# A change to a kernel

A Trainium2 kernel in raw Bass. Each change is traced through the code before it is run; then its result is given, and at the end why.

## The inputs

From the reference program:

~~~python
kernel_name = 'mk_gnn_ffn_d1_gnn_r16_d39c63'
~~~

The reference program's inputs, by name, type and shape:

~~~text
x: float32 [6250, 256]
src: int32 [100000]
dst: int32 [100000]
L0_gnn_W: float32 [256, 256]
L0_gnn_att_src: float32 [8, 32]
L0_gnn_att_dst: float32 [8, 32]
L0_gnn_bias: float32 [256]
L0_gnn_W_res: float32 [256, 256]
L0_gnn_ln1_g: float32 [256]
L0_gnn_ln1_b: float32 [256]
L0_gnn_ln2_g: float32 [256]
L0_gnn_ln2_b: float32 [256]
L0_gnn_ffn_w1: float32 [256, 1024]
L0_gnn_ffn_b1: float32 [1024]
L0_gnn_ffn_w2: float32 [1024, 256]
L0_gnn_ffn_b2: float32 [256]
L0_ffn_Wr: float32 [256, 8]
L0_ffn_br: float32 [8]
L0_ffn_ln_g: float32 [8, 256]
L0_ffn_ln_b: float32 [8, 256]
L0_ffn_W1: float32 [8, 256, 1024]
L0_ffn_b1: float32 [8, 1024]
L0_ffn_W2: float32 [8, 1024, 256]
L0_ffn_b2: float32 [8, 256]
~~~

## The kernel

This version passes the check below. Parts that the changes do not touch are left out, as marked.

~~~python
from contextlib import ExitStack
import concourse.bass as bass
from concourse import mybir
F32 = mybir.dt.float32
I32 = mybir.dt.int32
BF16 = mybir.dt.bfloat16
U32 = mybir.dt.uint32
F32R = mybir.dt.float32r
ALU = mybir.AluOpType
ACT = mybir.ActivationFunctionType
AX = mybir.AxisListType
P = 128
# ... lines 13 to 15 left out
def build(nc, x, src, dst, gW, att_src, att_dst, g_bias, gW_res, ln1_g, ln1_b, ln2_g, ln2_b,
          f_w1, f_b1, f_w2, f_b2, Wr, br, ln_g, ln_b, W1, b1, W2, b2, out):
    N, D = x.shape
    HEADS, HD = att_src.shape
    HID = f_w1.shape[1]
    E = Wr.shape[1]
    KC = D // P
    MC = HID // P
# ... lines 24 to 26 left out
    NEB = dst.shape[0] // EB
    WIN = NT + 1
    GS = 8
    NG = -(-(NEB + NT - 1) // GS)
    NSTEP = NG * GS
    NK = -(-NSTEP // P)
# ... lines 33 to 38 left out
    SLOT = 2 * P
    NS = (2 * N + E * (SLOT - 1)) // SLOT
    CAP = -(-N // SLOT) * SLOT + SLOT
    XROW = D + 1 + E
    SQ = 32
    assert SLOT // SQ * KC * SQ == 2 * D
    NGB = 4
    ctx = ExitStack()
    with ctx:
        pe, dve, act, pool, sp = nc.tensor, nc.vector, nc.scalar, nc.gpsimd, nc.sync
        def sem(name):
            return ctx.enter_context(nc.semaphore(name))
        def dram(name, shape, dt=F32):
            return nc.dram_tensor(name, shape, dt, kind="Internal").ap()
# ... lines 53 to 57 left out
            return tensor[:, offset:offset + size].rearrange(
                f"p ({' '.join(names)}) -> p {' '.join(names)}", **{n: d for n, d in zip(names, shape)})
        def tiles_of(b):
            return min(4, NT - 4 * b)
        def rows_of(b):
            return slice(4 * b * P, (4 * b + tiles_of(b)) * P)
        node_table = dram("node_table", [NT * P, ROW])
        residual = dram("residual", [NT * P, D])
        turned = dram("turned", [NT, P, D])
        step_new = dram("step_new", [NK * P, EB])
        step_last = dram("step_last", [NK * P, EB])
        expert_rows = dram("expert_rows", [E * CAP + SLOT, XROW])
        step_win = dram("step_win", [NK * P, 1], I32)
        WSZ = KC * HID
        PIECE = 512
        NPIECE = 2 * WSZ // PIECE
        split_w = dram("split_w", [E + 1, 2, 2, P, WSZ])
        bank = [ctx.enter_context(nc.psum_tensor(f"bank{i}", [P, 512], F32)) for i in range(8)]
        def keep(name, shape, dt=F32):
            return ctx.enter_context(nc.sbuf_tensor(name, shape, dt))
        ident = keep("ident", [P, P])
        iota_row = keep("iota_row", [P, P])
        iota16 = keep("iota16", [P, P], BF16)
        ident16 = keep("ident16", [P, P], BF16)
# ... lines 82 to 91 left out
        pos = keep("pos", [P, 2, 4, 2], I32)
        slot_number = keep("slot_number", [1, NS], I32)
        fill_id = keep("fill_id", [P, 2], I32)
# ... lines 95 to 97 left out
        def sb1(name, shape, dt=F32):
            return early.enter_context(nc.sbuf_tensor(name, shape, dt))
        OH0 = NGB * GT * ROW
        OT0 = OH0 + 2 * GT * P
        edge_mem = sb1("edge_mem", [P, OT0 + 2 * GT * P])
# ... lines 103 to 120 left out
        src_col = sb1("src_col", [P, NK * P, 2], I32)
        dst_col = sb1("dst_col", [P, NK * P, 2])
        last_col = sb1("last_col", [P, NK * P, 2])
        win_row = sb1("win_row", [1, NSTEP], I32)
        win_delta = sb1("win_delta", [1, NG, GS], I32)
        win_word = sb1("win_word", [1, NG], I32)
        g1 = sb1("g1", [P, 2, KC])
        node_sum = [[sb1(f"node_{name}{i}", shape) for name, shape in (("stats", [P, 4, 6]), ("mv", [P, 4, 2]), ("root", [P, 4]))]
                    for i in range(2)]
        Wres = sb1("Wres", [P, KC, D])
        bias_row = sb1("bias_row", [1, D])
        xn_in, res_out = [[sb1(f"{n}{i}", [P, D]) for i in range(2)] for n in ("xn_in", "res_out")]
        PB0 = OH0
        first = part(PB0, NEB).bitcast(I32)
        first_w = part(PB0 + 400, NEB)
        iota_b = part(PB0 + 800, 400).bitcast(I32)
        le = part(PB0 + 1200, NEB)
        rows_i = part(PB0 + 1600, NK, EB).bitcast(I32)
        rows_s = part(PB0 + 1600 + NK * EB, NK, EB)
        rows_d = part(PB0 + 1600 + 2 * NK * EB, NK, EB + 2)
        rows_n = part(PB0 + 1600 + 3 * NK * EB + 16, NK, EB)
        assert PB0 + 1600 + 4 * NK * EB + 16 <= OT0 + 2 * GT * P
        src_f = rows_i[:, :, :].bitcast(F32)
        count = sb1("count", [P, 4 * 5])
        kf, tf, wf = count[:, 0:NK], count[:, NK:2 * NK], count[:, 2 * NK:3 * NK]
        kcol = sb1("kcol", [P, NK], I32)
        tk_i = sb1("tk_i", [P, NK], I32)
        wk_i = sb1("wk_i", [P, NK], I32)
        iota_i = part(OT0 + 2 * GT * P - P, P).bitcast(I32)
        seg_new = [sb1(f"seg_new{i}", [HEADS * GS, EB]) for i in range(2)]
        seg_last = [sb1(f"seg_last{i}", [HEADS * GS, EB]) for i in range(2)]
        seg_max = sb1("seg_max", [HEADS * GS, EB])
        asrc = sb1("asrc", [P, 2, GS, HEADS])
        cand = sb1("cand", [P, 3, 2, GS, HEADS + 1], BF16)
        cand_rest = sb1("cand_rest", [P, 2, GS, HEADS])
        old = sb1("old", [P, GS, 2 * HEADS])
        newm = sb1("newm", [P, GS, HEADS])
        nodeval = sb1("nodeval", [P, GS, 2 * HEADS])
        parts = sb1("parts", [P, 3, GS, 2 * HEADS], BF16)
        rest = sb1("rest", [P, GS, 2 * HEADS])
        shift0 = sb1("shift0", [P, GS, HEADS])
        absent = sb1("absent", [P, GS])
        exponent = sb1("exponent", [P, GT + GS, HEADS])
        score, scale_arg = exponent[:, 0:GT, :], exponent[:, GT:GT + GS, :]
        piece_full = [sb1(f"piece_full{i}", [P, PIECE]) for i in range(2)]
        piece_hi, piece_lo = ([sb1(f"piece_{n}{i}", [P, PIECE], F32R) for i in range(2)] for n in ("hi", "lo"))
# ... lines 167 to 178 left out
        slot_i = sb4("slot_i", [1, 3, NS], I32)
        fill_at = sb4("fill_at", [1, E], I32)
        filling = sb4("filling", [P, 2, XROW])
        middle = ExitStack()
        def sb2(name, shape, dt=F32):
            return middle.enter_context(nc.sbuf_tensor(name, shape, dt))
# ... lines 185 to 217 left out
        ids = sb2("ids", [P, NT], I32)
# ... lines 219 to 223 left out
        def sb3(name, shape, dt=F32):
            return late.enter_context(nc.sbuf_tensor(name, shape, dt))
        NTB = 6
        eround = sb3("expert_rounded", [P, 8 * WSZ + 4 * MC * SLOT + 4 * KC * SLOT], F32R)
# ... lines 228 to 230 left out
        ehid_hi, ehid_lo = [[cut(eround, o + (2 * s_ + i) * MC * SLOT, MC, SLOT) for i in range(2)] for s_ in range(2)]
        o += 4 * MC * SLOT
        xin_hi, xin_lo = [[cut(eround, o + (2 * s_ + i) * KC * SLOT, KC, SLOT) for i in range(2)] for s_ in range(2)]
        b2_b = cut(win_mem, 0, E, D)
        expert_mem = sb3("expert_mem", [P, 6 * XROW + 6 * D + 4 * SLOT + 2 * KC * SLOT])
        xin = [cut(expert_mem, i * 2 * XROW, SLOT // SQ, KC * SQ) for i in range(3)]
        xmeta = [cut(expert_mem, i * 2 * XROW + 2 * D, 2, 1 + E) for i in range(3)]
        o = 6 * XROW
        yout = [cut(expert_mem, o + i * 2 * D, 2, D) for i in range(3)]
        o += 6 * D
        ehid_full = [cut(expert_mem, o + i * 2 * SLOT, 2, SLOT) for i in range(2)]
        o += 4 * SLOT
        xin_full = cut(expert_mem, o, KC, SLOT)
        o += KC * SLOT
        xin_turned = cut(expert_mem, o, SLOT // SQ, KC, SQ)
        slot_tok, slot_gate = sb3("slot_tok", [P, NTB, 2], I32), sb3("slot_gate", [P, NTB, 2])
        par = [sb3(f"par{i}", [P, 2 * KC + MC]) for i in range(3)]
        late.close()
        const_loaded, small_loaded = sem("const_loaded"), sem("small_loaded")
        pool_const, dve_const, dve_step, act_step, pool_step = (
            sem(n) for n in ("pool_const", "dve_const", "dve_step", "act_step", "pool_step"))
        x_loaded = [sem(f"x_loaded{i}") for i in range(3)]
        win_set = sem("win_set")
        tail_cleared = sem("tail_cleared")
        stats_ready, root_ready, normed = sem("stats_ready"), sem("root_ready"), sem("normed")
        x_turned, xnT_ready = sem("x_turned"), sem("xnT_ready")
        h_made, h_kept, table_written = sem("h_made"), sem("h_kept"), sem("table_written")
        turned_stored = [sem(f"turned_stored{i}") for i in range(2)]
        res_consts, res_made, res_kept = sem("res_consts"), sem("res_made"), sem("res_kept")
        xn_loaded, residual_written = [[sem(f"{n}{i}") for i in range(2)] for n in ("xn_loaded", "residual_written")]
        prep_loaded, steps_located, win_stored = sem("prep_loaded"), sem("steps_located"), sem("win_stored")
        firsts_ready, firsts_spread, counted_steps = sem("firsts_ready"), sem("firsts_spread"), sem("counted_steps")
        rows_gathered, new_ready, last_ready = sem("rows_gathered"), sem("new_ready"), sem("last_ready")
        steps_stored = sem("steps_stored")
        cols_turned, cols_copied, src_as_float = sem("cols_turned"), sem("cols_copied"), sem("src_as_float")
        gathered = [sem(f"gathered{i}") for i in range(NGB)]
        seg_loaded = [sem(f"seg_loaded{i}") for i in range(2)]
        oh_ready, oh_turned, oht_ready, oh_wide = sem("oh_ready"), sem("oh_turned"), sem("oht_ready"), sem("oh_wide")
        asrc_ready, asrc_turned = sem("asrc_ready"), sem("asrc_turned")
        scanned, masked = sem("scanned"), sem("masked")
        cand_turned, cand_high, cand_left, cand_middle, cand_split = (
            sem(n) for n in ("cand_turned", "cand_high", "cand_left", "cand_middle", "cand_split"))
        maxima_made, maxima_read = sem("maxima_made"), sem("maxima_read")
# ... lines 274 to 280 left out
        def nodes_sp():
# ... lines 282 to 287 left out
            with nc.allow_non_contiguous_dma(reason="a few small vectors, one element per partition"):
# ... lines 289 to 329 left out
        def step(ins):
            ins.then_inc(dve_step, 1)
            dve_steps[0] += 1
            return dve_steps[0]
        def stats_of(srcs, which):
# ... lines 335 to 342 left out
            return dve.tensor_scalar(mv[:, 0:n, 1], mv[:, 0:n, 1], EPS, None, ALU.add)
        def normalize(j, to, xt, which):
            _, mv, rstd = norm_bufs[which]
            return dve.tensor_scalar(to, xt, mv[:, j, 0:1], rstd[:, j:j + 1], ALU.subtract, ALU.mult)
# ... lines 347 to 349 left out
        def nodes_dve():
# ... lines 351 to 354 left out
            dve.tensor_copy(ident16[:, :], ident[:, :]).then_inc(dve_const, 1)
# ... lines 356 to 373 left out
        def attention_columns():
            dve.wait_ge(const_loaded, 16 * n_const)
            for k in range(KC):
                for s in range(2):
                    t = step(dve.tensor_tensor(att_tmp, Wc[:, k, 0:D], att[:, s, :], ALU.mult))
                    dve.wait_ge(dve_step, t)
                    last = k == KC - 1 and s == 1
                    ins = dve.tensor_reduce(Wc[:, k, D + s * HEADS:D + (s + 1) * HEADS],
                                            att_tmp.rearrange("p (h d) -> p h d", d=HD), AX.X, ALU.add)
# ... lines 383 to 387 left out
        def node_stats(b):
# ... lines 389 to 397 left out
            dve.tensor_scalar(mv[:, 0:n, 1], mv[:, 0:n, 1], 1.0 + EPS, EPS * EPS, ALU.mult, ALU.add).then_inc(stats_ready, 1)
        def node_norm(b):
            _, mv, root = node_sum[b % 2]
            dve.wait_ge(root_ready, b + 1)
            for j in range(tiles_of(b)):
                xt = xs[b % 3][:, j, :]
                ins = dve.tensor_scalar(xt, xt, mv[:, j, 0:1], root[:, j:j + 1], ALU.subtract, ALU.mult)
            ins.then_inc(normed, 1)
        def nodes_pool():
            pool.memset(ident[:, :], 0.0).then_inc(pool_const, 1)
# ... lines 408 to 410 left out
            pool.affine_select(out=ident[:, :], in_=ident[:, :], compare_op=ALU.not_equal,
# ... lines 412 to 425 left out
        def nodes_pe():
            pe.wait_ge(pool_const, 7)
            for i in range(NB + 2):
                if 1 <= i <= NB:
                    b = i - 1
                    pe.wait_ge(normed, b + 1)
                    for k in range(KC):
                        if b >= 1:
                            pe.wait_ge(xnT_ready, KC * (b - 1) + k + 1)
                        for j in range(tiles_of(b)):
                            ins = pe.transpose(bank[k][:, j * P:(j + 1) * P], xs[b % 3][:, j, k * P:(k + 1) * P], ident[:, :])
                        ins.then_inc(x_turned, 1)
                prep_pe(i)
                if i >= 2:
# ... lines 440 to 442 left out
                    for j in range(tiles_of(b)):
# ... lines 444 to 446 left out
                        for k in range(KC):
                            ins = pe.matmul(bank[2 + w % 3][:, 0:D + 2 * HEADS], xnT[b % 2][:, k, j * P:(j + 1) * P],
                                            Wc[:, k, :], start=(k == 0), stop=(k == KC - 1))
                        ins.then_inc(h_made, 1)
        def nodes_act():
            for i in range(NB + 2):
                if 1 <= i <= NB:
# ... lines 454 to 459 left out
                    for k in range(KC):
                        act.wait_ge(x_turned, KC * b + k + 1)
                        act.activation(xnT[b % 2][:, k, 0:n * P], bank[k][:, 0:n * P], ACT.Identity,
                                       scale=g1[:, 0, k:k + 1], bias=g1[:, 1, k:k + 1]).then_inc(xnT_ready, 1)
                if i >= 2:
                    b = i - 2
                    act.wait_ge(win_set, 2)
                    for j in range(tiles_of(b)):
                        w = 4 * b + j
                        act.wait_ge(h_made, w + 1)
                        act.copy(win[:, w, 0:AGG].rearrange("p (h c) -> p h c", c=HC)[:, :, 0:HD],
                                 bank[2 + w % 3][:, 0:D].rearrange("p (h d) -> p h d", d=HD))
                        act.copy(win[:, w, AGG:WROW], bank[2 + w % 3][:, D:D + 2 * HEADS]).then_inc(h_kept, 1)
        dst_rows = dst.rearrange("(b e) -> b e", e=EB)
        src_rows = src.rearrange("(b e) -> b e", e=EB)
        COLS = (7, 8, 10)
        GATHER_AT = (3, 4)
        def prep_sp(i):
            if i == 0:
                with nc.allow_non_contiguous_dma(reason="one element per edge block"):
                    sp.dma_start(first[0:1, :], dst_rows[:, 0:1].rearrange("b o -> o b")).then_inc(prep_loaded, 16)
            if i == 2:
                with nc.allow_non_contiguous_dma(reason="one element per step"):
                    sp.wait_ge(steps_located, 2)
                    sp.dma_start(step_win.rearrange("(c p) o -> p (c o)", p=P), wk_i[:, :]).then_inc(win_stored, 16)
            if i == 6:
                with nc.allow_non_contiguous_dma(reason="one element per step"):
                    sp.wait_ge(win_stored, 16)
                    sp.dma_start(win_row[:, :], step_win[0:NSTEP, :].rearrange("k o -> o k")).then_inc(prep_loaded, 16)
                sp.wait_ge(new_ready, 1)
                sp.dma_start(step_new.rearrange("(c p) e -> p c e", p=P), rows_n).then_inc(steps_stored, 16)
            if i == 9:
                sp.wait_ge(last_ready, 1)
                sp.dma_start(step_last.rearrange("(c p) e -> p c e", p=P), rows_n).then_inc(steps_stored, 16)
        def prep_pool(i):
            if i == 0:
                pool.iota(iota_b[0:1, 0:NEB], pattern=[[1, NEB]], base=0, channel_multiplier=0).then_inc(pool_const, 1)
                pool.iota(kcol[:, :], pattern=[[P, NK]], base=0, channel_multiplier=1).then_inc(pool_const, 1)
            if i in GATHER_AT:
                pool.wait_ge(steps_located, 1)
                half = -(-NK // 2)
                for c in (range(half), range(half, NK))[GATHER_AT.index(i)]:
                    at = bass.IndirectOffsetOnAxis(ap=tk_i[:, c:c + 1], axis=0)
                    pool.indirect_dma_start(rows_i[:, c, :], None, dst_rows, at).then_inc(rows_gathered, 16)
                    pool.indirect_dma_start(rows_s[:, c, :].bitcast(I32), None, src_rows, at).then_inc(rows_gathered, 16)
        def prep_pe(i):
            if i == 0:
                pe.wait_ge(firsts_ready, 1)
                pe.wait_ge(pool_const, 7)
                pe.matmul(bank[7][:, 0:NEB], ones[0:1, :], first_w[0:1, :], start=True, stop=True).then_inc(firsts_spread, 1)
            if i in COLS:
                if i == COLS[2]:
                    pe.wait_ge(last_ready, 1)
                else:
                    pe.wait_ge(src_as_float, 1)
                for q in range(NK * 2):
                    c, j, at = q // 2, q % 2, 2 * NK * COLS.index(i) + q
                    if at >= 2:
                        pe.wait_ge(cols_copied, at - 1)
                    source = (src_f[:, c, j * P:(j + 1) * P], rows_d[:, c, 1 + j * P:1 + (j + 1) * P],
                              rows_n[:, c, j * P:(j + 1) * P])[COLS.index(i)]
                    pe.transpose(bank[5 + q % 2][:, 0:P], source, ident[:, :]).then_inc(cols_turned, 1)
        def prep_dve(i):
            if i == 0:
                dve.wait_ge(prep_loaded, 16)
                dve.wait_ge(pool_const, 9)
                t = step(dve.tensor_single_scalar(first[0:1, :], first[0:1, :], 7, ALU.arith_shift_right))
                dve.wait_ge(dve_step, t)
                t = step(dve.tensor_scalar(first_w[0:1, :], first[0:1, :], float(NT - 1), None, ALU.min))
                dve.wait_ge(dve_step, t)
                t = step(dve.memset(first_w[0:1, 0:1], 0.0))
                dve.wait_ge(dve_step, t)
                dve.tensor_tensor(first_w[0:1, :], first_w[0:1, :], iota_b[0:1, 0:NEB], ALU.add).then_inc(firsts_ready, 1)
            if i == 1:
                t = step(dve.tensor_copy(kf, kcol[:, :]))
                dve.wait_ge(dve_step, t)
                dve.wait_ge(firsts_spread, 1)
                for c in range(NK):
                    t = step(dve.tensor_scalar(le, bank[7][:, 0:NEB], kf[:, c:c + 1], None, ALU.is_le))
                    dve.wait_ge(dve_step, t)
                    ins = dve.tensor_reduce(tf[:, c:c + 1], le, AX.X, ALU.add)
                    if c < NK - 1:
                        t = step(ins)
                        dve.wait_ge(dve_step, t)
                    else:
                        ins.then_inc(counted_steps, 1)
                        dve.wait_ge(counted_steps, 1)
            if i == 2:
                t = step(dve.tensor_scalar(tf, tf, -1.0, None, ALU.add))
                dve.wait_ge(dve_step, t)
                dve.tensor_copy(tk_i[:, :], tf).then_inc(steps_located, 1)
                t = step(dve.tensor_tensor(wf, kf, tf, ALU.subtract))
                dve.wait_ge(dve_step, t)
                dve.tensor_copy(wk_i[:, :], wf).then_inc(steps_located, 1)
                t = step(dve.tensor_scalar(kf, wf, float(P), None, ALU.mult))
                dve.wait_ge(dve_step, t)
            if i == 9:
                wr = win_row[:, :].rearrange("o (g k) -> o g k", k=GS)
                dve.wait_ge(prep_loaded, 32)
                t = step(dve.tensor_tensor(win_delta[:, :, 1:GS], wr[:, :, 1:GS], wr[:, :, 0:1].to_broadcast([1, NG, GS - 1]), ALU.subtract))
                t = step(dve.tensor_copy(win_word[:, :], wr[:, :, 0]))
                dve.wait_ge(dve_step, t)
                for k in range(1, GS):
                    t = step(dve.tensor_single_scalar(win_delta[:, :, k], win_delta[:, :, k], 3 + 3 * k, ALU.logical_shift_left))
                    dve.wait_ge(dve_step, t)
                    t = step(dve.tensor_tensor(win_word[:, :], win_word[:, :], win_delta[:, :, k], ALU.bitwise_or))
                    dve.wait_ge(dve_step, t)
            if i == 6:
                dve.wait_ge(rows_gathered, 16 * 2 * NK)
                t = step(dve.memset(rows_d[:, :, :], -1.0e6))
                dve.wait_ge(dve_step, t)
                for c in range(NK):
                    t = step(dve.tensor_scalar(rows_d[:, c, 1:EB + 1], rows_i[:, c, :], kf[:, c:c + 1], None, ALU.subtract))
                dve.wait_ge(dve_step, t)
                dve.tensor_copy(src_f, rows_s.bitcast(I32)).then_inc(src_as_float, 1)
                for c in range(NK):
                    t = step(dve.tensor_tensor(rows_n[:, c, :], rows_d[:, c, 1:EB + 1], rows_d[:, c, 0:EB], ALU.not_equal))
                dve.wait_ge(dve_step, t)
                dve.tensor_scalar(rows_n, rows_n, -BIG, None, ALU.mult).then_inc(new_ready, 1)
            if i in COLS:
                target = (src_col, dst_col, last_col)[COLS.index(i)]
                for q in range(NK * 2):
                    c, j = q // 2, q % 2
                    dve.wait_ge(cols_turned, 2 * NK * COLS.index(i) + q + 1)
                    dve.tensor_copy(target[:, c * P:(c + 1) * P, j], bank[5 + q % 2][:, 0:P]).then_inc(cols_copied, 1)
            if i == 9:
                dve.wait_ge(steps_stored, 16)
                for c in range(NK):
                    ins = dve.tensor_tensor(rows_n[:, c, :], rows_d[:, c, 1:EB + 1], rows_d[:, c, 2:EB + 2], ALU.not_equal)
                ins.then_inc(last_ready, 1)
        b_asrc, b_cand, b_edge = bank[0], bank[0], bank[1]
        b_ms = bank[1][:, 16 * GT:16 * GT + 9 * GS]
        b_exp = bank[2][:, 0:(GT + GS) * HEADS].rearrange("p (t h) -> p t h", h=HEADS)
        wgt, scale = b_exp[:, 0:GT, :], b_exp[:, GT:GT + GS, :]
        b_res = bank[3][:, 0:D]
# ... lines 595 to 611 left out
        def load_piece(i):
# ... lines 613 to 615 left out
            at, width = q // part * whole, min(columns, PIECE)
            if i >= 2:
                sp.wait_ge(piece_low, i - 1)
            sp.dma_start(piece_full[i % 2][:, :].rearrange("p (k c) -> p k c", k=whole),
                         W_pieces[which][e][:, at:at + whole, q % part * width:(q % part + 1) * width]).then_inc(piece_loaded[i % 2], 16)
# ... lines 621 to 641 left out
        def edges_pool():
            pool.wait_ge(table_written, n_table)
            pool.wait_ge(cols_copied, 2 * NK * 3)
            for g in range(NG):
# ... lines 646 to 649 left out
                for t in range(GT):
                    k = g * GS + t // 2
                    pool.indirect_dma_start(
                        gath[g % NGB][:, t, :], None, node_table,
                        bass.IndirectOffsetOnAxis(ap=src_col[:, k, t % 2:t % 2 + 1], axis=0)).then_inc(gathered[g % NGB], 16)
        def edges_sp():
# ... lines 656 to 658 left out
            with nc.allow_non_contiguous_dma(reason="small vectors, one element per partition"):
# ... lines 660 to 713 left out
        def edges_act():
            act.wait_ge(cols_copied, 2 * NK * 3)
            act.wait_ge(new_ready, 1)
            act.wait_ge(steps_stored, 32)
            for g in range(-1, NG + 1):
                n = g + 1
                if n < NG:
# ... lines 721 to 732 left out
                    for q in range(2):
                        act.wait_ge(oh_turned, 2 * n + q + 1)
                        act.copy(onehot_t[n % 2][:, q * GT // 2:(q + 1) * GT // 2, :],
                                 bank[3 + q][:, :].bitcast(BF16).rearrange("p (t n) -> p t n", n=P)).then_inc(oht_ready, 1)
# ... lines 737 to 768 left out
        def edges_pe():
            pe.wait_ge(edge_setup, 1)
            pe.wait_ge(cols_copied, 2 * NK * 3)
# ... lines 772 to 774 left out
            for g in range(-1, NG + 1):
# ... lines 776 to 779 left out
                if n < NG:
                    o16 = onehot16[n % 2]
                    pe.wait_ge(oh_ready, n + 1)
                    for q in range(2):
# ... lines 784 to 787 left out
                        turned = bank[3 + q][:, :].bitcast(BF16)
# ... lines 789 to 794 left out
                    for j in range(2):
                        ins = pe.transpose(b_asrc[0:HEADS * GS, j * P:(j + 1) * P], asrc[:, j, :, :].rearrange("p k h -> p (k h)"), ident[:, :])
# ... lines 797 to 807 left out
                if n < NG:
                    pe.wait_ge(masked, n + 1)
                    for j in range(2):
                        ins = pe.transpose(b_cand[:, EB + j * 64:EB + (j + 1) * 64], seg_max[:, j * P:(j + 1) * P], ident[0:64, 0:64])
# ... lines 812 to 826 left out
        def sum_step(g, k):
            at = g * GS + k
            pe.wait_ge(weighted, NM * g + piece_of(2 * k + 1) + 1)
            pe.wait_ge(oh_wide, g + 1)
            if at >= 3:
                pe.wait_ge(added, at - 2)
            for j in range(2):
                ins = pe.matmul(bank[5 + at % 3][:, 0:AGG], onehot[g % 2][:, 2 * k + j, :], gath[g % NGB][:, 2 * k + j, 0:AGG],
                                start=(j == 0), stop=(j == 1))
            ins.then_inc(summed, 1)
        def edges_dve():
            words = {}
            def window(g, k):
# ... lines 840 to 844 left out
                return nc.s_assert_within(w, 0, WIN - 1, skip_runtime_bounds_check_because="a step's window is at most WIN - 1")
            def node_chain(g):
# ... lines 847 to 849 left out
                t = step(dve.tensor_scalar(absent[:, :], ms[:, :, HEADS], BIG, -BIG, ALU.mult, ALU.add))
                dve.wait_ge(dve_step, t)
                dve.tensor_tensor(newm[:, :, :], ms[:, :, 0:HEADS], absent[:, :].unsqueeze(2).to_broadcast([P, GS, HEADS]), ALU.add).then_inc(maxima_read, 1)
# ... lines 853 to 869 left out
                for m in (newm[:, :, :], old[:, :, 0:HEADS]):
                    t = step(dve.tensor_tensor(m, m, nodeval[:, :, 0:HEADS], ALU.add))
                yield
                dve.wait_ge(dve_step, t)
                step(dve.scalar_tensor_tensor(nodeval[:, :, HEADS:2 * HEADS], newm[:, :, :], SLOPE, newm[:, :, :], ALU.mult, ALU.max))
                t = step(dve.scalar_tensor_tensor(shift0[:, :, :], old[:, :, 0:HEADS], SLOPE, old[:, :, 0:HEADS], ALU.mult, ALU.max))
# ... lines 876 to 890 left out
            def messages(g, m):
# ... lines 892 to 895 left out
                dve.tensor_tensor(rows_, rows_, wgt[:, r, :].unsqueeze(3).to_broadcast([P, end - first_, HEADS, HC]), ALU.mult).then_inc(weighted, 1)
# ... lines 897 to 900 left out
            for g in range(-1, NG + 1):
                n = g + 1
                if g >= 0:
                    small = node_chain(g) if g < NG else iter(())
                    next(small, None)
                    for k in range(GS if g >= 1 else 0):
                        p, at = g - 1, (g - 1) * GS + k
# ... lines 908 to 914 left out
                        if at:
                            dve.wait_ge(added, at)
                        t_scaled = step(dve.tensor_tensor(acc_h, acc_h, scale[:, k, :].unsqueeze(2).to_broadcast([P, HEADS, HC]), ALU.mult))
                        next(small, None)
                        dve.wait_ge(dve_step, t_scaled)
                        dve.wait_ge(summed, at + 1)
                        dve.tensor_tensor(acc, acc, bank[5 + at % 3][:, 0:AGG], ALU.add).then_inc(added, 1)
# ... lines 922 to 924 left out
                if n < NG:
# ... lines 926 to 931 left out
                    dve.tensor_tensor_scan(seg_max[:, :], seg_new[n % 2][:, :], b_asrc[0:HEADS * GS, 0:EB], -BIG, ALU.add, ALU.max).then_inc(scanned, 1)
                    dve.wait_ge(scanned, n + 1)
                    dve.tensor_tensor(seg_max[:, :], seg_max[:, :], seg_last[n % 2][:, :], ALU.mult).then_inc(masked, 1)
                if 0 <= g < NG:
# ... lines 936 to 941 left out
                    t = step(dve.tensor_tensor(score[:, :, :], gb[:, :, AGG:ROW], ev[:, :, 0:HEADS], ALU.add))
                    dve.wait_ge(dve_step, t)
                    t = step(dve.scalar_tensor_tensor(score[:, :, :], score[:, :, :], SLOPE, score[:, :, :], ALU.mult, ALU.max))
# ... lines 945 to 974 left out
        filled_sp, filled_act, filling_ready = sem("filled_sp"), sem("filled_act"), sem("filling_ready")
# ... lines 976 to 997 left out
        def layer_sp():
# ... lines 999 to 1014 left out
            sp.dma_start(out[NT * P:, :].rearrange("(p i) c -> p i c", i=2), filling[:, :, 0:D]).then_inc(filled_sp, 16)
            sp.dma_start(expert_rows[E * CAP:, :].rearrange("(p i) c -> p i c", i=2), filling[:, :, :]).then_inc(filled_sp, 16)
# ... lines 1017 to 1069 left out
        def gelus(b, m):
# ... lines 1071 to 1076 left out
            src_ap = bank[HID_BANK[m % 3]][:, 0:n * P]
# ... lines 1078 to 1088 left out
        def copy_zT(b):
# ... lines 1090 to 1092 left out
            for k in range(KC):
                act.wait_ge(z_turned, KC * b + k + 1)
                act.copy(zT[:, k, 0:n * P], bank[k][:, 0:n * P]).then_inc(zT_ready, 1)
        def scale_outT(b):
# ... lines 1097 to 1101 left out
            for k in range(KC):
                act.wait_ge(out_turned, KC * b + k + 1)
                for d in (outT_full[:, k, 0:n * P], out_hi[i][:, k, 0:n * P]):
                    ins = act.activation(d, bank[k][:, 0:n * P], ACT.Identity, scale=g2[:, 0, k:k + 1], bias=g2[:, 1, k:k + 1])
# ... lines 1106 to 1141 left out
        def dispatch(b):
# ... lines 1143 to 1145 left out
            for j in range(batch_tiles(b)):
                w = tiles_before(b) + j
                r = P if w < NT - 1 else last_rows
                for s_ in range(2):
                    pool.indirect_dma_start(
                        expert_rows, bass.IndirectOffsetOnAxis(ap=pos[0:r, b % 2, j, s_:s_ + 1], axis=0),
                        win[0:r, w, 0:XROW], None).then_inc(dispatched[b % 2], 16)
# ... lines 1153 to 1174 left out
        def hid_product(b, m):
            n, at = batch_tiles(b), MC * b + m
# ... lines 1177 to 1180 left out
            prev = at - 3 if m >= 3 else MC * (b - 1) + max(q for q in range(MC) if q % 3 == m % 3)
            if prev >= 0:
                pe.wait_ge(hid_ready, prev + 1)
            for k in range(KC):
                ins = split_product(bank[bk][:, 0:n * P], [w[:, k, m * P:(m + 1) * P] for w in (fw1_hi, fw1_lo)],
                                    [a[b % 2][:, k, 0:n * P] for a in (out_hi, out_lo)], k == 0, k == KC - 1)
            ins.then_inc(hid_made, 1)
        def out_product(b, j):
            w, o_ = tiles_before(b) + j, bank[4 + j % 2][:, 0:D]
# ... lines 1190 to 1201 left out
        def turn_out(b):
            pe.wait_ge(merged, b + 1)
            for k in range(KC):
# ... lines 1205 to 1208 left out
                for j in range(batch_tiles(b)):
                    ins = pe.transpose(bank[k][:, j * P:(j + 1) * P], rows[b % 4][:, j, k * P:(k + 1) * P], ident[:, :])
                ins.then_inc(out_turned, 1)
        def turn_z(b):
            pe.wait_ge(z_ready, b + 1)
            for k in range(KC):
# ... lines 1215 to 1217 left out
                for j in range(batch_tiles(b)):
                    ins = pe.transpose(bank[k][:, j * P:(j + 1) * P], zrow[:, j, k * P:(k + 1) * P], ident[:, :])
                ins.then_inc(z_turned, 1)
        def logits(b):
# ... lines 1222 to 1224 left out
            for j in range(batch_tiles(b)):
                for k in range(KC):
                    ins = pe.matmul(bank[6][:, j * E:(j + 1) * E], zT[:, k, j * P:(j + 1) * P], wr_sb[:, k, :],
                                    start=(k == 0), stop=(k == KC - 1))
            ins.then_inc(logits_made, 1)
        def count_places(b):
# ... lines 1231 to 1234 left out
            for j in range(n):
                for i in range(j + 1):
                    pe.matmul(bank[6][:, j * E:(j + 1) * E], (tri16 if i == j else ones16)[:, :], both[:, i, :],
                              start=(i == 0), stop=(i == j))
            for i in range(n):
                ins = pe.matmul(bank[6][:, 4 * E:5 * E], ones16[:, :], both[:, i, :], start=(i == 0), stop=(i == n - 1))
            ins.then_inc(counted, 1)
        def layer_dve_program():
# ... lines 1243 to 1257 left out
            def merge(b):
# ... lines 1259 to 1265 left out
                v(dve.tensor_tensor(rv, wv[:, :, :, 0:HD], rec[:, 0:n, :].unsqueeze(3).to_broadcast([P, n, HEADS, HD]), ALU.mult))
                yield
                dve.wait_ge(res_loaded[i], 16 * (b // 2 + 1))
                dve.tensor_tensor(r[:, 0:n, :], r[:, 0:n, :], res_in[i][:, 0:n, :], ALU.add).then_inc(res_used, 1)
# ... lines 1270 to 1274 left out
                dve.tensor_scalar(var, var, EPS, None, ALU.add).then_inc(m_stats, 1)
                yield
            def merge_scale(b):
# ... lines 1278 to 1280 left out
                dve.scalar_tensor_tensor(m_nm[:, 0:n], mv[:, 0:n, 0], -1.0, rstd[:, 0:n], ALU.mult, ALU.mult).then_inc(m_scaled, 1)
            def z_statistics(b):
# ... lines 1283 to 1287 left out
                dve.tensor_scalar(z_arg[:, 0, 0:n], var, EPS, None, ALU.add).then_inc(z_stats, 1)
                dve.tensor_scalar(z_arg[:, 1, 0:n], var, 1.0 + EPS, EPS * EPS, ALU.mult, ALU.add).then_inc(z_stats, 1)
            def z_scale(b):
                n, mu = batch_tiles(b), norm_bufs[1][1][:, 0:batch_tiles(b), 0]
                dve.wait_ge(z_root, b + 1)
                dve.scalar_tensor_tensor(z_nm[:, :, 0:n], mu.unsqueeze(1).to_broadcast([P, 2, n]), -1.0, z_rs[:, :, 0:n],
                                         ALU.mult, ALU.mult).then_inc(z_scaled, 1)
            def base(b):
# ... lines 1296 to 1299 left out
                v(dve.tensor_tensor(r, r, g2_row.unsqueeze(1).to_broadcast([P, n, D]), ALU.mult))
                v(dve.tensor_tensor(r, r, cst.unsqueeze(1).to_broadcast([P, n, D]), ALU.add))
                dve.wait_ge(rows_loaded[i], row_loads(b))
                dve.tensor_tensor(r, r, x_in[i][:, 0:n, :], ALU.add).then_inc(base_ready, 1)
# ... lines 1304 to 1310 left out
            def add_ff(b, j):
# ... lines 1312 to 1316 left out
                dve.tensor_tensor(r, r, bank[4 + j % 2][:, 0:D], ALU.add).then_inc(x1_ready, 1)
            def gates_shift(b):
# ... lines 1319 to 1321 left out
                dve.tensor_tensor(p, bank[6][:, 0:n * E].rearrange("p (t e) -> p t e", e=E),
                                  br_b[:, :].unsqueeze(1).to_broadcast([P, n, E]), ALU.add).then_inc(logits_read, 1)
                dve.wait_ge(logits_read, b + 1)
                v(dve.tensor_reduce(tok[:, 0, 0:n], p, AX.X, ALU.max))
                dve.tensor_tensor(p, p, tok[:, 0, 0:n].unsqueeze(2).to_broadcast([P, n, E]), ALU.subtract).then_inc(probs_shifted, 1)
            def gates_top(b):
# ... lines 1328 to 1330 left out
                v(dve.tensor_reduce(tok[:, 0, 0:n], p, AX.X, ALU.add))
                v(dve.reciprocal(tok[:, 0, 0:n], tok[:, 0, 0:n]))
                v(dve.tensor_tensor(p, p, tok[:, 0, 0:n].unsqueeze(2).to_broadcast([P, n, E]), ALU.mult))
# ... lines 1334 to 1339 left out
            def gates_rows(b):
# ... lines 1341 to 1345 left out
                if b == NB - 1:
                    v(dve.tensor_scalar(sel[:, n - 1, :, :], sel[:, n - 1, :, :], valid[:, :], None, ALU.mult))
                if b >= 1:
                    dve.wait_ge(counted, b)
                dve.tensor_tensor(both[:, 0:n, :], s2[:, :, 0, :], s2[:, :, 1, :], ALU.add).then_inc(both_ready, 1)
                v(dve.tensor_tensor(tok[:, 1, 0:n], top8[:, 0:n, 0], top8[:, 0:n, 1], ALU.add))
                v(dve.reciprocal(tok[:, 1, 0:n], tok[:, 1, 0:n]))
                dve.wait_ge(both_ready, b + 1)
                v(dve.tensor_tensor(p, p, both[:, 0:n, :], ALU.mult))
                v(dve.tensor_tensor(win[:, w0:w0 + n, D + 1:XROW], p, tok[:, 1, 0:n].unsqueeze(2).to_broadcast([P, n, E]), ALU.mult))
                dve.tensor_copy(win[:, w0:w0 + n, D:D + 1].bitcast(I32), ids[:, w0:w0 + n].unsqueeze(2)).then_inc(gated, 1)
                dve.wait_ge(gated, b + 1)
            def places(b):
# ... lines 1359 to 1361 left out
                v(dve.tensor_tensor(pl, bank[6][:, 0:n * E].rearrange("p (t e) -> p t e", e=E),
                                    filled[:, :].unsqueeze(1).to_broadcast([P, n, E]), ALU.add))
                dve.tensor_tensor(filled[:, :], filled[:, :], bank[6][:, 4 * E:5 * E], ALU.add).then_inc(places_read, 1)
                dve.wait_ge(places_read, b + 1)
                v(dve.tensor_tensor(s2, s2, pl.unsqueeze(2).to_broadcast([P, n, 2, E]), ALU.mult))
                v(dve.tensor_reduce(tok[:, 0:2, 0:n].rearrange("p s t -> p t s"), s2, AX.X, ALU.add))
# ... lines 1368 to 1371 left out
            def setup():
# ... lines 1373 to 1375 left out
                dve.tensor_scalar(filled[:, :], iota_row[:, 0:E], float(CAP), None, ALU.mult).then_inc(layer_dve, 1)
                dve.wait_ge(dve_step, step(dve.memset(filling[:, :, :], 0.0)))
                dve.tensor_copy(filling[:, :, D].bitcast(I32), fill_id[:, :]).then_inc(filling_ready, 1)
            def constants():
                dve.wait_ge(layer_vectors, 48)
                v(dve.tensor_tensor(cst, cst, ln2_b_row, ALU.add))
# ... lines 1382 to 1446 left out
            eng.wait_ge(zT_ready, KC * NB)
            eng.wait_ge(outT_ready, KC * NB)
            eng.wait_ge(x1_written[0], 16 * ((NB + 1) // 2))
            eng.wait_ge(x1_written[1], 16 * (NB // 2))
        def all_dispatched(eng):
            eng.wait_ge(dispatched[0], 16 * 2 * sum(batch_tiles(b) for b in range(0, NB, 2)))
            eng.wait_ge(dispatched[1], 16 * 2 * sum(batch_tiles(b) for b in range(1, NB, 2)))
        def experts_sp():
            sp.wait_ge(slots_ready, 1)
            for e in range(1, E, 2):
                at = sp.value_load(fill_at[0:1, e:e + 1], min_val=0, max_val=E * CAP)
                sp.dma_start(expert_rows[bass.ds(at, SLOT), :].rearrange("(p i) c -> p i c", i=2), filling[:, :, :]).then_inc(filled_sp, 16)
            sp.wait_ge(slots_ready, 2)
            layer_ended(sp)
            for i in range(2):
                sp.wait_ge(piece_stored[i], 32 * ((N_PIECES + 1 - i) // 2))
            expert, row, changed = {}, {}, {}
            def pick(j):
                expert[j] = sp.value_load(slot_i[0:1, 0, j:j + 1], min_val=0, max_val=E - 1)
                row[j] = sp.value_load(slot_i[0:1, 1, j:j + 1], min_val=0, max_val=E * CAP)
                if j >= 2:
                    changed[j] = sp.value_load(slot_i[0:1, 2, j:j + 1], min_val=0, max_val=1)
            def load_w(j, which, sems):
                for part, to in enumerate((w1_hi, w1_lo) if which == 0 else (w2_hi, w2_lo)):
                    flat = to[j % 2].rearrange("p a b -> p (a b)").bitcast(F32)
                    from_ = split_w[bass.ds(expert[j], 1), which, part, :, :].rearrange("o p c -> (o p) c")
# ... lines 1473 to 1487 left out
            sp.wait_ge(filled_sp, 16 * (2 + E // 2))
            sp.wait_ge(filled_act, 16 * (E - E // 2))
            for j in range(NS + 3):
                if 1 <= j < NS:
                    pick(j)
                if j < NS:
                    if j >= 3:
                        sp.wait_ge(slot_turned, j - 2)
                        sp.wait_ge(tok_taken, j - 2)
                    for a in range(P // SQ):
                        columns = slice(a * KC * SQ, (a + 1) * KC * SQ)
                        sp.dma_start(xin[j % 3][a * SQ:(a + 1) * SQ, :, :], expert_rows[bass.ds(row[j], SLOT), columns].rearrange("(b j) x -> j b x", j=SQ)).then_inc(slot_in[j % 3], 16)
                    sp.dma_start(xmeta[j % 3], expert_rows[bass.ds(row[j], SLOT), D:XROW].rearrange("(t p) c -> p t c", p=P)).then_inc(slot_in[j % 3], 16)
                if j == 0:
                    sp.dma_start(b2_b, b2.rearrange("e d -> (e d)").unsqueeze(0).to_broadcast([P, E * D]).rearrange("p (e d) -> p e d", d=D)).then_inc(b2_loaded, 16)
                if 1 <= j <= NS:
                    load_w2(j - 1)
                if 1 <= j < NS:
                    load_w1(j)
            sp.wait_ge(slot_added, 16 * 2 * NS)
        def experts_dve():
            def v(ins):
                dve.wait_ge(dve_step, step(ins))
            cnt, slots, upto = [per_exp[:, i, :] for i in range(3)]
            slots_i = per_exp[:, 3, :].bitcast(I32)
            sj, se, ss, su, sr = [slot_f[:, i, :] for i in range(5)]
            dve.tensor_copy(fill_at[:, :], filled[0:1, :]).then_inc(slots_ready, 1)
            v(dve.tensor_scalar(cnt, iota_row[:, 0:E], float(CAP), None, ALU.mult))
            v(dve.tensor_tensor(cnt, filled[:, :], cnt, ALU.subtract))
            v(dve.tensor_scalar(slots_i, cnt, float(SLOT - 1), None, ALU.add))
            v(dve.tensor_single_scalar(slots_i, slots_i, 8, ALU.arith_shift_right))
            v(dve.tensor_copy(slots, slots_i))
            v(dve.tensor_tensor_scan(upto, slots, ones[:, 0:E], 0.0, ALU.add, ALU.mult))
# ... lines 1521 to 1523 left out
            v(dve.tensor_reduce(se, slot_e[:, :, :], AX.X, ALU.add))
            v(dve.tensor_tensor(slot_e[:, :, :], slot_e[:, :, :], slots[0:1, :].unsqueeze(1).to_broadcast([1, NS, E]), ALU.mult))
            v(dve.tensor_reduce(ss, slot_e[:, :, :], AX.X, ALU.add))
            v(dve.tensor_scalar(su, se, float(E), None, ALU.is_equal))
            v(dve.tensor_tensor(sr, sj, ss, ALU.subtract))
            v(dve.tensor_scalar(sr, sr, float(SLOT), None, ALU.mult))
            v(dve.scalar_tensor_tensor(sr, se, float(CAP), sr, ALU.mult, ALU.add))
            v(dve.tensor_scalar(ss, su, -1.0, 1.0, ALU.mult, ALU.add))
            v(dve.tensor_tensor(sr, sr, ss, ALU.mult))
            v(dve.scalar_tensor_tensor(sr, su, float(E * CAP), sr, ALU.mult, ALU.add))
            v(dve.tensor_copy(slot_i[:, 1, :], sr))
            v(dve.tensor_scalar(se, se, float(E - 1), None, ALU.min))
# ... lines 1536 to 1540 left out
            def take(j):
# ... lines 1542 to 1551 left out
                step(dve.tensor_copy(slot_tok[:, j % NTB, :], xmeta[j % 3][:, :, 0].bitcast(I32)))
                dve.tensor_copy(slot_gate[:, j % NTB, :].unsqueeze(2), xmeta[j % 3][:, :, bass.ds(e + 1, 1)]).then_inc(tok_taken, 1)
# ... lines 1554 to 1565 left out
            def result(j):
                if j == 0:
                    dve.wait_ge(b2_loaded, 16)
                for t in range(2):
# ... lines 1570 to 1573 left out
                    dve.tensor_tensor(y, bank[5 + t][:, 0:D], b2_b[:, expert[j], :], ALU.add).then_inc(y_read, 1)
                    dve.wait_ge(y_read, 2 * j + t + 1)
                    dve.tensor_scalar(y, y, slot_gate[:, j % NTB, t:t + 1], None, ALU.mult).then_inc(y_ready, 1)
# ... lines 1577 to 1581 left out
                    if 0 <= jf < NS:
                        hidden(jf, m)
                    if m == SCALE_AT and 0 <= jt < NS:
                        rows_low(jt)
                if 0 <= js:
                    result(js)
        SCALE_AT = 5
        IN_LOADS = P // SQ + 1
        def experts_act():
            act.wait_ge(slots_ready, 1)
            for e in range(0, E, 2):
                at = act.value_load(fill_at[0:1, e:e + 1], min_val=0, max_val=E * CAP)
                act.dma_start(expert_rows[bass.ds(at, SLOT), :].rearrange("(p i) c -> p i c", i=2), filling[:, :, :]).then_inc(filled_act, 16)
            layer_ended(act)
            def scale_rows(j):
                i = j % 2
                act.wait_ge(slot_turned, j + 1)
                act.wait_ge(par_ready, j + 1)
                if j >= 2:
                    act.wait_ge(ehid_made, MC * (j - 1))
                if j >= 1:
                    act.wait_ge(slot_low, j)
                for k in range(KC):
                    for d in (xin_full[:, k, :], xin_hi[i][:, k, :]):
                        ins = act.activation(d.rearrange("p (b j) -> p b j", j=SQ), xin_turned[:, :, k, :], ACT.Identity,
                                             scale=par[j % 3][:, k:k + 1], bias=par[j % 3][:, KC + k:KC + k + 1])
                ins.then_inc(slot_scaled, 1)
            for j in range(NS + 2):
                jt, jf = j - 1, j - 2
                for m in range(MC):
                    if 0 <= jf < NS:
                        at = (MC // 2) * jf + m // 2
                        act.wait_ge(ehid_made, MC * jf + m + 1)
                        if at >= 2 and m % 2 == 0:
                            act.wait_ge(ehid_low_done, at - 1)
                        if jf >= 2 and m == 0:
                            act.wait_ge(y_made, 2 * (jf - 1))
                        for d in (ehid_full[m // 2 % 2][:, m % 2, :], ehid_hi[jf % 2][:, m, :]):
                            ins = act.activation(d, bank[1 + m % 4][:, 0:SLOT], ACT.Gelu, bias=par[jf % 3][:, 2 * KC + m:2 * KC + m + 1])
# ... lines 1621 to 1623 left out
        def experts_pool():
            layer_ended(pool)
            for js in range(NS):
# ... lines 1627 to 1629 left out
                for t in range(2):
                    pool.indirect_dma_start(
                        out, bass.IndirectOffsetOnAxis(ap=slot_tok[:, js % NTB, t:t + 1], axis=0), yout[js % 3][:, t, :], None,
                        compute_op=ALU.add).then_inc(slot_added, 16)
        def experts_pe():
            layer_ended(pe)
            for j in range(NS + 3):
                jf, js = j - 2, j - 3
                if 0 <= jf < NS:
# ... lines 1639 to 1641 left out
                    for m in range(MC):
                        at = MC * jf + m
                        if at >= 4:
                            pe.wait_ge(gelu_done, at - 3)
                        for k in range(KC):
                            ins = split_product(bank[1 + m % 4][:, 0:SLOT], [w[i][:, k, m * P:(m + 1) * P] for w in (w1_hi, w1_lo)],
                                                [a[i][:, k, :] for a in (xin_hi, xin_lo)], k == 0, k == KC - 1)
                        ins.then_inc(ehid_made, 1)
                if js >= 0:
# ... lines 1651 to 1653 left out
                    for t in range(2):
                        if js >= 1:
                            pe.wait_ge(y_read, 2 * (js - 1) + t + 1)
                        for m in range(MC):
                            ins = split_product(bank[5 + t][:, 0:D], [h[i][:, m, t * P:(t + 1) * P] for h in (ehid_hi, ehid_lo)],
# ... lines 1659 to 1712 left out
~~~

## The check

Each version is built for the chip and then run in the instruction-level simulator with its race detector on. The run must end, and the outputs must be finite and agree with the reference within bounds. A version can fail by a data race, a semaphore race, a deadlock, NaN or inf, wrong values, a read of memory that it has not written, or a refusal by the build. The simulator fills memory that was never written with NaN and refuses most reads of bytes that still belong to an earlier tile. The race detector takes semaphore waits and drains, with what follows from them, as order. Queue order serves between TensorE's matmuls and transposes, except in the row-tile case below; on another engine it does not order a compute instruction's write after an earlier compute instruction's read, whatever the distance. It also counts as data races, when nothing orders them, two engines on one PSUM bank and 32-partition quadrant, reads included; two matmuls from different row tiles of one tiling mode into one bank and quadrant; and two Pool instructions in which different Q7 cores both read or both write the same 16 partitions, the cores being counted from each operand's start partition. A wait on an engine's compute instruction covers its earlier compute instructions. Most reads of SBUF or PSUM bytes last written under another tensor's name are refused, padding included.

## Change 1, to the kernel above

~~~diff
--- before.py
+++ after.py
@@ -1455,7 +1455,7 @@
             sp.wait_ge(slots_ready, 1)
             for e in range(1, E, 2):
                 at = sp.value_load(fill_at[0:1, e:e + 1], min_val=0, max_val=E * CAP)
-                sp.dma_start(expert_rows[bass.ds(at, SLOT), :].rearrange("(p i) c -> p i c", i=2), filling[:, :, :]).then_inc(filled_sp, 16)
+                sp.dma_start(expert_rows[bass.ds(at, SLOT), D:XROW].rearrange("(p i) c -> p i c", i=2), filling[:, :, D:XROW]).then_inc(filled_sp, 16)
             sp.wait_ge(slots_ready, 2)
             layer_ended(sp)
             for i in range(2):
@@ -1498,7 +1498,7 @@
                         columns = slice(a * KC * SQ, (a + 1) * KC * SQ)
                         sp.dma_start(xin[j % 3][a * SQ:(a + 1) * SQ, :, :], expert_rows[bass.ds(row[j], SLOT), columns].rearrange("(b j) x -> j b x", j=SQ)).then_inc(slot_in[j % 3], 16)
                     sp.dma_start(xmeta[j % 3], expert_rows[bass.ds(row[j], SLOT), D:XROW].rearrange("(t p) c -> p t c", p=P)).then_inc(slot_in[j % 3], 16)
-                if j == 0:
+                if j == 2:
                     sp.dma_start(b2_b, b2.rearrange("e d -> (e d)").unsqueeze(0).to_broadcast([P, E * D]).rearrange("p (e d) -> p e d", d=D)).then_inc(b2_loaded, 16)
                 if 1 <= j <= NS:
                     load_w2(j - 1)
@@ -1591,7 +1591,7 @@
             act.wait_ge(slots_ready, 1)
             for e in range(0, E, 2):
                 at = act.value_load(fill_at[0:1, e:e + 1], min_val=0, max_val=E * CAP)
-                act.dma_start(expert_rows[bass.ds(at, SLOT), :].rearrange("(p i) c -> p i c", i=2), filling[:, :, :]).then_inc(filled_act, 16)
+                act.dma_start(expert_rows[bass.ds(at, SLOT), D:XROW].rearrange("(p i) c -> p i c", i=2), filling[:, :, D:XROW]).then_inc(filled_act, 16)
             layer_ended(act)
             def scale_rows(j):
                 i = j % 2
~~~

### Trace

1. The hunks in order.
 - Hunk 1, `experts_sp`: the odd-expert fill into `expert_rows` narrows from all XROW = D+1+E columns to `D:XROW`. It reads `filling[:, :, D:XROW]` and increments `filled_sp`.
 - Hunk 2, `experts_sp`: the `b2_b` load (`b2_loaded`, 16) moves from j == 0 to j == 2.
 - Hunk 3, `experts_act`: the same narrowing for even experts, with `filled_act`.

2. Shapes of the narrowed fills. The destination is SLOT = 256 rows by 1+E columns, split "(p i) c" into [128, 2, 1+E]. The source `filling[:, :, D:XROW]` is [128, 2, 1+E]. The counts match and the last dim is contiguous on both sides. The source partitions come from dim 0. The operands are legal.

3. Semaphore counts of the fills. `sp.wait_ge(filled_sp, 16 * (2 + E // 2))` expects two setup stores plus E//2 fills. `filled_act` expects E - E//2. The number of DMAs is unchanged and each still adds 16, so both waits are met.

4. Is b2 still loaded in time? `result(js)` with js = 0 does `dve.wait_ge(b2_loaded, 16)`. PE starts js = 0 at j = 3. SP at j = 0 issues the slot-0 loads. At j = 1 it issues slot 1, then `load_w2(0)` and `load_w1(1)`. At j = 2 it issues slot 2 and then b2. The waits on `slot_turned` and `tok_taken` in this loop begin at j = 3, after the b2 issue.

5. Could a weight load before b2 wait on `result(0)`? The body around `load_w2` and `load_w1` is left out. The two-deep rings (`to[j % 2]`) give w2 of slot 0 and w1 of slot 1 their first use in this phase, so reuse there need not depend on a result. No printed line forms a cycle. `b2_b` lies in `win_mem`, last read by the dispatch scatters. A later load is no earlier than the old one and follows the same waits.

6. Who writes columns 0:D of the expert rows? `dispatch` scatters `win[0:r, w, 0:XROW]` to the rows in `pos`, one row per chosen token. Per expert these rows run from e*CAP to `filled[e]`. `setup` starts `filled` at e*CAP and `places` adds the counts. `fill_at` is a copy of final `filled`, so the old fill covered the 256 rows after the last token. `layer_sp` stores full `filling` only to `expert_rows[E * CAP:, :]`, the spare slot.

7. Who reads them? At slot j, for a = 0..3, SP copies `expert_rows[bass.ds(row[j], SLOT), columns]`, where `columns` runs over a*KC*32 to (a+1)*KC*32. The four together cover 0:D, for all 256 rows. With an example count of 300 tokens, `slots_i` is (300+255)>>8 = 2. The second slot starts at e*CAP+256 and reads rows 256..511, of which only 256..299 were dispatched. Rows 300..511 now have columns D:XROW written (300..555 filled) and columns 0:D never written.

8. Does a middle or last slot escape? A full slot reads only dispatched rows. An unused slot has row = E*CAP, written in full. The last slot of any expert whose count is not a multiple of 256 reads unwritten bytes. `expert_rows` is an Internal DRAM tensor with no other initial write in the printed lines. Every expert would need a multiple of 256 for this to be avoided, which drawn routing practically never gives.

9. Does the zero gate hide the values? Never-written memory holds NaN. `xin` is turned, scaled by `ACT.Identity`, multiplied and passed through Gelu. Then `dve.tensor_scalar(y, y, slot_gate..., ALU.mult)` multiplies by 0, and NaN times 0 is NaN. Products keep tokens apart: a token is a column of the moving operand in the first and of the stationary operand in the second. The damage therefore goes to the padding token's row, accumulated into the tail of `out` through `fill_id`. The gate closes nothing.

10. Ordering of the fills against the loads: SP waits for `filled_sp` and `filled_act` in full before the slot loop. The columns D:XROW read by `xmeta` are written by then. No race is added.

11. Weighing. The b2 move closes on the j = 3 first use. The narrowed fills leave columns 0:D of the padding rows unwritten, and the `xin` DMA reads them on every schedule. The first event is that read of never-written DRAM; NaN follows it downstream. The forecast is a failure by a read of memory never written, with a NaN report as the nearest alternative.

Verdict before the run: it reads memory that it has not written, or goes out of bounds (chance of passing: 4 in 100).

### Result

The version produced NaN or inf.

~~~text
NonfiniteError: expert_rows has 7616 nan elements, 46.484375%
~~~

## Why change 1 failed

Another version passed the same check. Against the failing version (the hunks that bear on the fault; 7 others are left out):

~~~diff
--- before.py
+++ after.py
@@ -1455,7 +1451,7 @@
             sp.wait_ge(slots_ready, 1)
             for e in range(1, E, 2):
                 at = sp.value_load(fill_at[0:1, e:e + 1], min_val=0, max_val=E * CAP)
-                sp.dma_start(expert_rows[bass.ds(at, SLOT), D:XROW].rearrange("(p i) c -> p i c", i=2), filling[:, :, D:XROW]).then_inc(filled_sp, 16)
+                sp.dma_start(expert_rows[bass.ds(at, SLOT), :].rearrange("(p i) c -> p i c", i=2), filling[:, :, :]).then_inc(filled_sp, 16)
             sp.wait_ge(slots_ready, 2)
             layer_ended(sp)
             for i in range(2):
@@ -1591,7 +1587,7 @@
             act.wait_ge(slots_ready, 1)
             for e in range(0, E, 2):
                 at = act.value_load(fill_at[0:1, e:e + 1], min_val=0, max_val=E * CAP)
-                act.dma_start(expert_rows[bass.ds(at, SLOT), D:XROW].rearrange("(p i) c -> p i c", i=2), filling[:, :, D:XROW]).then_inc(filled_act, 16)
+                act.dma_start(expert_rows[bass.ds(at, SLOT), :].rearrange("(p i) c -> p i c", i=2), filling[:, :, :]).then_inc(filled_act, 16)
             layer_ended(act)
             def scale_rows(j):
                 i = j % 2
~~~

The change narrows both expert fills to `expert_rows[bass.ds(at, SLOT), D:XROW]`. `dispatch` writes full rows only for routed tokens, so the rows after an expert's last token keep columns 0:D unwritten, and the simulator holds NaN there. The slot loop still reads all SLOT = 256 rows through `expert_rows[bass.ds(row[j], SLOT), columns]`, KC*SQ columns at a time.

The message fits one such load. 7616 at 46.484375% gives 16384 elements, which is 256 rows of 64 columns. 7616 / 64 = 119 whole rows, leaving 137 dispatched. That split is likely, since the message names the tensor but not the instruction.

The repair returns both fills to `expert_rows[bass.ds(at, SLOT), :]` with `filling[:, :, :]`. That writes zeros over the padding rows' 0:D and cures the fault. The rule comes from the check: never-written memory is NaN, and the message shows the read is tested for it.

On a chip those bytes would be whatever DRAM held. By the code, finite leftovers that do not overflow on the way are multiplied by `slot_gate`, which is 0 for padding rows, and vanish. A NaN or infinity pattern would survive the multiply. What is accumulated into the tail of `out` therefore depends on the old contents; not run.

The trace in hindsight. The cause forecast was right: step 7 decided it, by following columns 0:D from the fill to the `xin` load. The event reported is the NaN itself, in `expert_rows`.

Step 11 misplaced it: "NaN follows it downstream". The true place is the source of the load, before any Gelu or gate multiply, so NaN was the report and not the nearest alternative.

Step 8's "practically never" is borne out by a part-filled slot, likely 137 of 256 rows.

Step 5 rested on left-out lines for the weight loads and for the last reader of `win_mem`. Step 9's claim that tokens stay apart rested on the left-out turning code. The result settles neither, and it does not test the b2 move; the printed hunks do not show whether the passing version keeps it.

To carry over. When a change narrows a fill that pads rows in DRAM, compare the columns still written with every column that later loads read from those padding rows; a zero gate applied afterwards does not make NaN in them harmless.
